# A change to a kernel

A Trainium2 kernel in raw Bass. Each change is traced through the code before it is run; then its result is given, and at the end why.

## The inputs

From the reference program:

~~~python
kernel_name = 'mk_adj_ffn_d1_adj_r2_d35f52'
~~~

The reference program's inputs, by name, type and shape:

~~~text
x: float32 [512, 128]
adj: int32 [512, 512]
L0_gnn_h_neigh: float32 [512, 128]
L0_gnn_Wq: float32 [128, 128]
L0_gnn_bq: float32 [128]
L0_gnn_Wk: float32 [128, 128]
L0_gnn_bk: float32 [128]
L0_gnn_Wv: float32 [128, 128]
L0_gnn_bv: float32 [128]
L0_gnn_Wo: float32 [128, 128]
L0_gnn_bo: float32 [128]
L0_gnn_E: float32 [2, 128]
L0_ffn_route_id: int32 [64]
L0_ffn_Wi: float32 [256, 128]
L0_ffn_bi: float32 [256]
L0_ffn_Wr: float32 [2, 16, 256, 256]
L0_ffn_br: float32 [2, 16, 256]
L0_ffn_Ws: float32 [2, 1, 256, 256]
L0_ffn_bs: float32 [2, 1, 256]
L0_ffn_Wo: float32 [128, 256]
L0_ffn_bo: float32 [128]
~~~

## The kernel

This version passes the check below. Parts that the changes do not touch are left out, as marked.

~~~python
from contextlib import ExitStack
import numpy as np
import concourse.bass as bass
from concourse import mybir
ALU = mybir.AluOpType
ACT = mybir.ActivationFunctionType
F32 = mybir.dt.float32
BF16 = mybir.dt.bfloat16
I32 = mybir.dt.int32
P = 128
N = 512
D = 128
C = N // P
H = 8
DH = D // H
HS = 32
HG = P // HS
G = H // HG
HID = 256
KH = HID // P
L = 2
E = 16
GR = 64
RPG = N // GR
PAIRS = E + C - 1
LAST = PAIRS - C + 1
EPS = 1e-5
NEG = -1e30
FLOOR = -1e15
TINY = 1e-30
MAXBANKS = 3
EXPBANK = 3
OUTBANK = 7
WPARTS = 4
EARLY = {}
LATE = {}
def _columns(table, fields):
    at = 0
    for name, width in fields:
        table[name] = (at, at + width)
        at += width
    return at
EARLY_W = _columns(EARLY, [("ident", P), ("wq", G * P), ("bq", G), ("hnT", N), ("ET", 2),
                           ("wk", G * P), ("bk", G), ("wv", G * P), ("bv", G * P)])
LATE_W = _columns(LATE, [("wo", D), ("bo", D), ("iota", N), ("tile_of", N), ("ones", P), ("row_no", C),
                         ("group_of", C), ("in_group", 1), ("cap", 1), ("wi", HID), ("bi", KH),
                         ("ws", L * KH * HID), ("fwo", KH * D), ("fbo", D)])
def gnn_ffn_kernel(nc, x, early, late, adj, adjT, route_tok, route_row, br, bs, wr, out):
    with ExitStack() as ctx:
        def sb(name, shape, dt=F32):
            return ctx.enter_context(nc.sbuf_tensor(name, shape, dt))
        def sem(name):
            return ctx.enter_context(nc.semaphore(name))
# ... lines 54 to 60 left out
        mask = sb("mask", [P, C, N], BF16)
        maskT = sb("maskT", [P, C, N], BF16)
        ident_b = sb("ident_b", [P, P], BF16)
# ... lines 64 to 68 left out
        xn = sb("xn", [P, C, D])
        xnT = sb("xnT", [P, N])
        msgT = sb("msgT", [P, N])
        qT = sb("qT", [P, G, N])
        kT = sb("kT", [P, G, N])
        qTm = sb("qTm", [P, G, N])
        v = sb("v", [P, C, G * P])
        junk = sb("junk", [P, 2, N], BF16)
        maxima = sb("maxima", [P, G, C, P])
        pT = sb("pT", [P, 2, HG, N])
        oT = sb("oT", [P, N])
        den = sb("den", [P, G, C, HG])
        rden = sb("rden", [P, G, C, HG])
        on = sb("on", [P, C, D])
# ... lines 83 to 89 left out
        route_r = sb("route_r", [P, GR], I32)
        key_r = sb("key_r", [P, GR])
        key_t = sb("key_t", [P, C])
        less = sb("less", [P, C + 1, GR])
        slot_g = sb("slot_g", [P, C])
        slot = sb("slot", [P, C])
        count = sb("count", [P, 1])
        first = sb("first", [P, 1])
        past = sb("past", [P, N])
        pair_r = sb("pair_r", [P, KH, N])
        onehot = sb("onehot", [P, N])
# ... lines 101 to 104 left out
        wsi = sb("wsi", [P, L, KH, HID])
        br_s = sb("br_s", [E, L * HID])
        bs_s = sb("bs_s", [E, L * HID])
        bias = sb("bias", [E, L * HID])
        w = [sb(f"w{l}", [P, E * KH * HID]) for l in range(L)]
        hT = [sb(f"hT{l}", [P, KH, N]) for l in range(L + 1)]
        hs = pT[:, 0, :, :].rearrange("p j (l h) -> p l j h", l=L)
        picked = pT[:, 1, 2:4, :].rearrange("p j n -> p (j n)")[:, 0:3 * KH * P].rearrange(
# ... lines 113 to 115 left out
        ps = ctx.enter_context(nc.psum_tensor("ps", [P, 8, N], F32))
        def e_(name):
            a, b = EARLY[name]
            return ea[:, a:b]
        def l_(name):
            a, b = LATE[name]
            return la[:, a:b]
        ident = e_("ident")
        wq = e_("wq").rearrange("p (g m) -> p g m", g=G)
        wk = e_("wk").rearrange("p (g m) -> p g m", g=G)
        ws = l_("ws").rearrange("p (l k h) -> p l k h", l=L, k=KH)
        fwo = l_("fwo").rearrange("p (k d) -> p k d", k=KH)
        wi = l_("wi")
# ... lines 129 to 135 left out
        w_in = [sem(f"w{l}_in") for l in range(L)]
        out_done = sem("out_done")
        dve_step = sem("dve_step")
        pool_step = sem("pool_step")
        var_ready = sem("var_ready")
        rstd_ready = sem("rstd_ready")
        half_ready = sem("half_ready")
        xn_ready = sem("xn_ready")
        xnT_psum = sem("xnT_psum")
        xnT_ready = sem("xnT_ready")
        msgT_ready = sem("msgT_ready")
        k_psum = sem("k_psum")
        k_ready = sem("k_ready")
        v_psum = sem("v_psum")
        v_ready = sem("v_ready")
        q_psum = sem("q_psum")
        q_ready = sem("q_ready")
        mask_ready = sem("mask_ready")
        maskT_ready = sem("maskT_ready")
        ident_b_ready = sem("ident_b_ready")
        maxima_zero = sem("maxima_zero")
        max_psum = sem("max_psum")
        max_read = sem("max_read")
        exp_psum = sem("exp_psum")
        exp_ready = sem("exp_ready")
# ... lines 161 to 173 left out
        pair_psum = sem("pair_psum")
# ... lines 175 to 183 left out
        bias_ready = sem("bias_ready")
# ... lines 185 to 200 left out
        def _(sp):
            sp.dma_start(xs[:], x.rearrange("(c p) d -> p c d", p=P)).then_inc(x_in, 16)
            sp.dma_start(ea[:], early).then_inc(early_in, 16)
            sp.dma_start(adj_i, adj.rearrange("(c p) n -> p c n", p=P)).then_inc(adj_in, 16)
            sp.dma_start(adjT_i, adjT.rearrange("(c p) n -> p c n", p=P)).then_inc(adjT_in, 16)
            sp.dma_start(route_t[:], route_tok).then_inc(route_in, 16)
            sp.dma_start(route_r[:], route_row.to_broadcast([P, GR])).then_inc(route_in, 16)
            sp.dma_start(la[:], late).then_inc(late_in, 16)
            sp.dma_start(br_s[:], br).then_inc(bias_in, 16)
            sp.dma_start(bs_s[:], bs.to_broadcast([E, L * HID])).then_inc(bias_in, 16)
            part = E // WPARTS * KH * HID
            for l in range(L):
                for n in range(WPARTS):
                    sp.dma_start(w[l][:, n * part:(n + 1) * part],
                                 wr[l, :, n * part:(n + 1) * part]).then_inc(w_in[l], 16)
            sp.wait_ge(res_ready, 1)
            sp.dma_start(out.rearrange("(c p) d -> p c d", p=P), res.rearrange("p (c d) -> p c d", c=C)).then_inc(out_done, 16)
            sp.wait_ge(out_done, 16)
        @block.gpsimd
        def _(pool):
            steps = [0]
            def link(ins):
                steps[0] += 1
                ins.then_inc(pool_step, 1)
                pool.wait_ge(pool_step, steps[0])
            nc.gpsimd.memset(maxima[:], 0.0).then_inc(maxima_zero, 1)
            link(nc.gpsimd.memset(half[:], -0.5))
            pool.wait_ge(var_ready, 1)
            nc.gpsimd.tensor_tensor(rstd[:], var_eps[:], half[:], ALU.pow).then_inc(rstd_ready, 1)
            pool.wait_ge(early_in, 16)
            nc.gpsimd.tensor_copy(ident_b[:], ident).then_inc(ident_b_ready, 1)
            pool.wait_ge(adjT_in, 16)
            for a in range(C):
                nc.gpsimd.tensor_scalar(maskT[:, a, :], adjT_i[:, a, :], 0.0, NEG,
                                        ALU.is_equal, ALU.mult).then_inc(maskT_ready, 1)
            pool.wait_ge(late_in, 16)
            pool.wait_ge(x_in, 16)
            for c in range(C):
                ins = nc.gpsimd.tensor_tensor(x_bo[:, c, :], xs[:, c, :], l_("bo"), ALU.add)
            ins.then_inc(x_bo_ready, 1)
            for l in range(L):
                for k in range(KH):
                    for m in range(KH):
                        cols = slice(m * P, (m + 1) * P)
                        if m == k:
                            ins = nc.gpsimd.tensor_tensor(wsi[:, l, k, cols], ws[:, l, k, cols], ident, ALU.add)
                        else:
                            ins = nc.gpsimd.tensor_copy(wsi[:, l, k, cols], ws[:, l, k, cols])
            ins.then_inc(wsi_ready, 1)
            pool.wait_ge(bias_in, 32)
            nc.gpsimd.tensor_tensor(bias[:], br_s[:], bs_s[:], ALU.add).then_inc(bias_ready, 1)
            pool.wait_ge(slot_ready, 1)
            for c in range(C):
                ins = nc.gpsimd.tensor_scalar(slot_d[:, c, :], ident, slot[:, c:c + 1], None, ALU.mult)
            ins.then_inc(slot_d_ready, 1)
            for c in range(C):
                ins = nc.gpsimd.tensor_scalar(gather[:, c, :], l_("iota"), slot[:, c:c + 1], None, ALU.is_equal)
            ins.then_inc(gather_ready, 1)
            pool.wait_ge(slot_r_ready, 1)
            for c in range(C):
                a = LATE["row_no"][0] + c
                ins = nc.gpsimd.tensor_scalar(scatter[:, c, :], slot_r[:], la[:, a:a + 1], None, ALU.is_equal)
            ins.then_inc(scatter_ready, 1)
            pool.wait_ge(var_ready, 2)
            nc.gpsimd.tensor_tensor(rstd[:], var_eps[:], half[:], ALU.pow).then_inc(rstd_ready, 1)
            pool.wait_ge(x2_ready, 1)
            for c in range(C):
                ins = nc.gpsimd.tensor_tensor(x2_bo[:, c, :], x2[:, c, :], l_("fbo"), ALU.add)
            ins.then_inc(x2_bo_ready, 1)
        @block.scalar
        def _(act):
            act.wait_ge(early_in, 16)
            for g in range(G):
                act.wait_ge(k_psum, g + 1)
                nc.scalar.activation(kT[:, g, :], ps[:, 1 + g, :], ACT.Identity,
                                     bias=e_("bk")[:, g:g + 1]).then_inc(k_ready, 1)
            act.wait_ge(xnT_psum, 1)
            nc.scalar.activation(xnT[:], ps[:, 0, :], ACT.Identity).then_inc(xnT_ready, 1)
            for g in range(G):
                for a in range(C):
                    step = g * C + a
                    if step >= 2:
                        act.wait_ge(pv_done, step - 1)
                    for half_ in range(2):
                        j = 2 * half_
                        act.wait_ge(exp_psum, HG * step + j + 2)
                        nc.scalar.activation(pT[:, step % 2, j:j + 2, :], ps[:, EXPBANK + j:EXPBANK + j + 2, :],
                                             ACT.Exp).then_inc(exp_ready, 1)
                    if g == 1 and a == 0:
                        act.wait_ge(pv_done, C)
                        nc.scalar.activation(oT[:], ps[:, OUTBANK, :], ACT.Identity).then_inc(oT_ready, 1)
                    if g == 1 and a == 1:
                        act.wait_ge(pair_psum, 1)
                        for k in range(KH):
                            ins = nc.scalar.activation(pair_r[:, k, :], ps[:, 1, :], ACT.Identity)
                        ins.then_inc(pair_ready, 1)
                    if g == 1 and a == 2:
                        act.wait_ge(slot_r_psum, 1)
                        nc.scalar.activation(slot_r[:], ps[:, 2, :], ACT.Identity).then_inc(slot_r_ready, 1)
            act.wait_ge(pv_done, G * C)
            act.wait_ge(o_psum, 1)
            nc.scalar.activation(oT[:], ps[:, OUTBANK, :], ACT.Identity).then_inc(oT_ready, 1)
            act.wait_ge(onT_psum, 1)
            nc.scalar.activation(onT[:], ps[:, 0, :], ACT.Identity).then_inc(onT_ready, 1)
            act.wait_ge(zT_psum, 1)
            nc.scalar.activation(zT[:], ps[:, 2, :], ACT.Identity).then_inc(zT_ready, 1)
            act.wait_ge(h0_psum, 1)
            nc.scalar.activation(hT[0][:, 0, :], ps[:, 3, :], ACT.Relu, bias=l_("bi")[:, 0:1]).then_inc(h0_act, 1)
            for l in range(L):
                base = 4 if l == 0 else 0
                for t in range(C):
                    act.wait_ge(pair_done, l * PAIRS + LAST + t)
                    nc.scalar.activation(hs[:, l, t, :], ps[:, base + t, 0:HID], ACT.Relu).then_inc(h_ready, 1)
            for t in range(C):
                act.wait_ge(y_psum, t + 1)
                nc.scalar.activation(y[:, t, :], ps[:, 4 + t, 0:D], ACT.Identity).then_inc(y_ready, 1)
        @block.vector
        def _(dve):
            steps = [0]
            def link(ins):
                steps[0] += 1
                ins.then_inc(dve_step, 1)
                dve.wait_ge(dve_step, steps[0])
            def layernorm(src, dst, n):
                for c in range(C):
                    ins = nc.vector.bn_stats(stats[:, c, :], src[:, c, :])
                link(ins)
                for c in range(C):
                    ins = nc.vector.bn_aggr(mv[:, c, :], stats[:, c, :])
                link(ins)
                nc.vector.tensor_scalar(var_eps[:], mv[:, :, 1], EPS, None, ALU.add).then_inc(var_ready, 1)
                dve.wait_ge(rstd_ready, n)
                for c in range(C):
                    ins = nc.vector.tensor_scalar(dst[:, c, :], src[:, c, :], mv[:, c, 0:1], rstd[:, c:c + 1],
                                                  ALU.subtract, ALU.mult)
                return ins
            dve.wait_ge(early_in, 16)
            a = EARLY["ET"][0] + 1
            nc.vector.tensor_scalar(msgT[:], e_("hnT"), ea[:, a:a + 1], None, ALU.add).then_inc(msgT_ready, 1)
            dve.wait_ge(x_in, 16)
            layernorm(xs, xn, 1).then_inc(xn_ready, 1)
            for g in range(G):
                dve.wait_ge(q_psum, g + 1)
                nc.vector.tensor_scalar(qT[:, g, :], ps[:, 5 + g, :], e_("bq")[:, g:g + 1], DH ** -0.5,
                                        ALU.add, ALU.mult).then_inc(q_ready, 1)
            dve.wait_ge(adj_in, 16)
            link(nc.vector.tensor_scalar(mask[:], adj_i, 0.0, NEG, ALU.is_equal, ALU.mult))
            dve.wait_ge(v_psum, 1)
            for b in range(2):
                ins = nc.vector.tensor_tensor(v[:, 2 * b:2 * b + 2, :], ps[:, 3 + b, :].rearrange("p (a m) -> p a m", a=2),
                                              e_("bv").unsqueeze(1).to_broadcast([P, 2, G * P]), ALU.add)
            ins.then_inc(v_ready, 1)
            dve.wait_ge(maxima_zero, 1)
            def group_max(g):
                u0 = g * (C * HG + 1)
                for c in range(C):
                    for j in range(HG):
                        u = u0 + c * HG + j
                        dve.wait_ge(max_psum, u + 1)
                        if u >= 2:
                            dve.wait_ge(max_read, u - 1)
                        nc.vector.tensor_tensor_reduce(junk[:, u % 2, :], ps[:, u % MAXBANKS, :], mask[:, c, :],
                                                       1.0, FLOOR, ALU.add, ALU.max,
                                                       maxima[:, g, c, HS * j + DH:HS * j + DH + 1]).then_inc(max_read, 1)
                u = u0 + C * HG
                dve.wait_ge(max_psum, u + 1)
                nc.vector.tensor_tensor(qTm[:, g, :], ps[:, u % MAXBANKS, :], qT[:, g, :], ALU.add)\
                    .then_inc(max_read, 1)
            def routing():
                dve.wait_ge(route_in, 32)
                dve.wait_ge(late_in, 16)
                nc.vector.scalar_tensor_tensor(key_r[:], route_r[:], float(GR), l_("iota")[:, 0:GR],
                                               ALU.mult, ALU.add)
                link(nc.vector.scalar_tensor_tensor(key_t[:], route_t[:], float(GR), l_("group_of"),
                                                    ALU.mult, ALU.add))
                for c in range(C):
                    ins = nc.vector.tensor_scalar(less[:, c, :], key_r[:], key_t[:, c:c + 1], None,
                                                  ALU.is_lt, ALU.add, accum_out=slot_g[:, c:c + 1])
                link(ins)
                nc.vector.tensor_scalar(slot[:], slot_g[:], float(RPG), l_("in_group"),
                                        ALU.mult, ALU.add).then_inc(slot_ready, 1)
                link(nc.vector.tensor_scalar(less[0:PAIRS, C, :], route_r[0:PAIRS, :], l_("row_no")[0:PAIRS, 0:1], None,
                                             ALU.is_le, ALU.add, accum_out=count[0:PAIRS, :]))
                link(nc.vector.tensor_scalar(first[0:PAIRS, :], count[0:PAIRS, :], float(RPG), l_("cap")[0:PAIRS, :],
                                             ALU.mult, ALU.min))
                nc.vector.tensor_scalar(past[0:PAIRS, :], l_("iota")[0:PAIRS, :], first[0:PAIRS, :], None,
                                        ALU.is_ge).then_inc(past_ready, 1)
            def pair_table():
                dve.wait_ge(pair_ready, 1)
                nc.vector.scalar_tensor_tensor(onehot[0:E, :], pair_r[0:E, 0, :], l_("row_no")[0:E, 0:1],
                                               l_("tile_of")[0:E, :], ALU.subtract, ALU.is_equal)\
                    .then_inc(onehot_ready, 1)
                numbers = l_("iota")[0:1, 0:PAIRS]
                link(nc.vector.tensor_scalar(turn[:, 0, :], numbers, pair_r[0:1, 0, P:P + 1], None, ALU.is_ge))
                link(nc.vector.scalar_tensor_tensor(turn[:, 1, :], numbers, pair_r[0:1, 0, 2 * P:2 * P + 1],
                                                    turn[:, 0, :], ALU.is_ge, ALU.add))
                link(nc.vector.scalar_tensor_tensor(turn[:, 2, :], numbers, pair_r[0:1, 0, 3 * P:3 * P + 1],
                                                    turn[:, 1, :], ALU.is_ge, ALU.add))
                nc.vector.tensor_tensor(table[:, 0, :], numbers, turn[:, 2, :], ALU.subtract).then_inc(table_ready, 1)
                nc.vector.tensor_copy(table[:, 1, :], turn[:, 2, :]).then_inc(table_ready, 1)
            def normalize(g):
                dve.wait_ge(o_psum, g + 1)
                o = ps[:, OUTBANK, :].rearrange("p (c j m) -> p c j m", c=C, j=HG)
                link(nc.vector.tensor_scalar(den[:, g], o[:, :, :, DH], TINY, None, ALU.max))
                link(nc.vector.reciprocal(rden[:, g], den[:, g]))
                on_g = on[:].rearrange("p c (g j d) -> p g c j d", g=G, j=HG)[:, g]
                for c in range(C):
                    ins = nc.vector.tensor_tensor(on_g[:, c], o[:, c, :, 0:DH],
                                                  rden[:, g, c].unsqueeze(2).to_broadcast([P, HG, DH]), ALU.mult)
                ins.then_inc(on_ready, 1)
# ... lines 411 to 428 left out
            def turned(l, t):
                base = 4 if l == 0 else 0
                dve.wait_ge(h_turned, l * C + t + 1)
                nc.vector.tensor_copy(hT[l + 1][:, :, t * P:(t + 1) * P],
                                      ps[:, base + t, HID:2 * HID].rearrange("p (k s) -> p k s", k=KH))\
                    .then_inc(hT_ready, 1)
            dve.wait_ge(table_ready, 2)
            for l in range(L):
                for i in range(PAIRS):
                    n = l * PAIRS + i
                    if l > 0 and i < C:
                        turned(l - 1, i)
                        dve.wait_ge(hT_ready, (l - 1) * C + i + 1)
                    if n >= 3:
                        dve.wait_ge(pair_done, n - 2)
                    t = dve.value_load(table[0:1, 1, i:i + 1], min_val=0, max_val=C - 1)
                    nc.vector.scalar_tensor_tensor(picked[:, n % 3], pair_r[:, :, bass.ds(t * P, P)], float(i),
                                                   hT[l][:, :, bass.ds(t * P, P)], ALU.is_equal, ALU.mult)\
                        .then_inc(picked_ready, 1)
            for t in range(C):
                turned(L - 1, t)
            dve.wait_ge(out_psum, 1)
            dve.wait_ge(x2_bo_ready, 1)
            nc.vector.tensor_tensor(res, ps[:, 0, :],
                                    x2_bo[:].rearrange("p c d -> p (c d)"), ALU.add).then_inc(res_ready, 1)
        @block.tensor
        def _(pe):
            def mm(o, a, b, start=True, stop=True, pos=None):
                return nc.tensor.matmul(o, a, b, start=start, stop=stop, skip_group_check=True, tile_position=pos)
            pe.wait_ge(msgT_ready, 1)
            for g in range(G):
                mm(ps[:, 1 + g, :], wk[:, g, :], msgT[:]).then_inc(k_psum, 1)
            for a in range(C):
                ins = mm(ps[:, 3 + a // 2, (a % 2) * G * P:(a % 2 + 1) * G * P], msgT[:, a * P:(a + 1) * P], e_("wv"))
            ins.then_inc(v_psum, 1)
            pe.wait_ge(xn_ready, 1)
            for c in range(C):
                ins = nc.tensor.transpose(ps[:, 0, c * P:(c + 1) * P], xn[:, c, :], ident)
            ins.then_inc(xnT_psum, 1)
            pe.wait_ge(xnT_ready, 1)
            for g in range(G):
                mm(ps[:, 5 + g, :], wq[:, g, :], xnT[:]).then_inc(q_psum, 1)
            def rows(j):
                return slice(HS * j, HS * (j + 1))
            def score_rows(g, c):
                for j in range(HG):
                    u = g * (C * HG + 1) + c * HG + j
                    if u >= MAXBANKS:
                        pe.wait_ge(max_read, u - MAXBANKS + 1)
                    mm(ps[:, u % MAXBANKS, :], qT[rows(j), g, c * P:(c + 1) * P], kT[rows(j), g, :],
                       pos=(HS * j, 0)).then_inc(max_psum, 1)
            def turn_maxima(g):
                u = g * (C * HG + 1) + C * HG
                pe.wait_ge(max_read, u)
                for c in range(C):
                    ins = nc.tensor.transpose(ps[:, u % MAXBANKS, c * P:(c + 1) * P], maxima[:, g, c, :], ident)
                ins.then_inc(max_psum, 1)
            def score_cols(g, a):
                step = g * C + a
                for j in range(HG):
                    if step >= 1:
                        pe.wait_ge(exp_ready, 2 * (step - 1) + j // 2 + 1)
                    mm(ps[:, EXPBANK + j, :], ident_b[:], maskT[:, a, :], stop=False)
                for j in range(HG):
                    mm(ps[:, EXPBANK + j, :], kT[rows(j), g, a * P:(a + 1) * P], qTm[rows(j), g, :],
                       start=False, pos=(HS * j, 0)).then_inc(exp_psum, 1)
            def add_values(g, a):
                step = g * C + a
                pe.wait_ge(exp_ready, 2 * step + 2)
                if g > 0 and a == 0:
                    pe.wait_ge(on_ready, g)
                for j in range(HG):
                    ins = mm(ps[rows(j), OUTBANK, :], v[:, a, g * P + HS * j:g * P + HS * (j + 1)], pT[:, step % 2, j, :],
                             start=(a == 0), stop=(a == C - 1), pos=(0, HS * j))
                ins.then_inc(pv_done, 1)
            def turn_outputs(g):
                pe.wait_ge(oT_ready, g + 1)
                for c in range(C):
                    ins = nc.tensor.transpose(ps[:, OUTBANK, c * P:(c + 1) * P], oT[:, c * P:(c + 1) * P], ident)
                ins.then_inc(o_psum, 1)
            pe.wait_ge(k_ready, G)
            pe.wait_ge(q_ready, G)
            for c in range(C):
                score_rows(0, c)
            turn_maxima(0)
            pe.wait_ge(max_read, C * HG + 1)
            pe.wait_ge(ident_b_ready, 1)
            pe.wait_ge(v_ready, 1)
            for a in range(C):
                pe.wait_ge(maskT_ready, a + 1)
                score_cols(0, a)
                if a >= 1:
                    add_values(0, a - 1)
                score_rows(1, a)
            add_values(0, C - 1)
            turn_maxima(1)
            pe.wait_ge(max_read, 2 * (C * HG + 1))
            score_cols(1, 0)
            turn_outputs(0)
            pe.wait_ge(past_ready, 1)
            mm(ps[:, 1, :], l_("ones")[0:PAIRS, :], past[0:PAIRS, :]).then_inc(pair_psum, 1)
            pe.wait_ge(slot_d_ready, 1)
            for c in range(C):
                ins = mm(ps[:, 2, c * P:(c + 1) * P], l_("ones"), slot_d[:, c, :])
# ... lines 533 to 549 left out
            ins.then_inc(attn_psum, 1)
            def acc(l, t):
                return ps[:, (4 if l == 0 else 0) + t, :]
            def add_bias(l):
                for t in range(C):
                    mm(acc(l, t)[:, 0:HID], onehot[0:E, t * P:(t + 1) * P], bias[:, l * HID:(l + 1) * HID], stop=False)
            def add_shared(l, t):
                for k in range(KH):
                    mm(acc(l, t)[:, 0:HID], hT[l][:, k, t * P:(t + 1) * P], wsi[:, l, k, :], start=False, stop=False)
            def turn_window(l, t):
                pe.wait_ge(h_ready, l * C + t + 1)
                for k in range(KH):
                    ins = nc.tensor.transpose(acc(l, t)[:, HID + k * P:HID + (k + 1) * P],
                                              hs[:, l, t, k * P:(k + 1) * P], ident)
                ins.then_inc(h_turned, 1)
            def add_pair(l, i):
                n = l * PAIRS + i
                e = pe.value_load(table[0:1, 0, i:i + 1], min_val=0, max_val=E - 1)
                t = pe.value_load(table[0:1, 1, i:i + 1], min_val=0, max_val=C - 1)
                pe.wait_ge(picked_ready, n + 1)
                flat = ps[:, 4 * (1 - l):4 * (2 - l), :].rearrange("p b n -> p (b n)")
                for k in range(KH):
                    ins = mm(flat[:, bass.ds(t * N, HID)], picked[:, n % 3, k, :],
                             w[l][:, bass.ds(e * (KH * HID) + k * HID, HID)], start=False, stop=(k == KH - 1))
                ins.then_inc(pair_done, 1)
            pe.wait_ge(onehot_ready, 1)
            pe.wait_ge(bias_ready, 1)
            add_bias(0)
            pe.wait_ge(z_ready, 1)
# ... lines 579 to 607 left out
            def out_window(t):
                pe.wait_ge(hT_ready, (L - 1) * C + t + 1)
                for k in range(KH):
                    ins = mm(ps[:, 4 + t, 0:D], hT[L][:, k, t * P:(t + 1) * P], fwo[:, k, :], start=(k == 0), stop=(k == KH - 1))
                ins.then_inc(y_psum, 1)
# ... lines 613 to 620 left out
            ins.then_inc(out_psum, 1)
def _pack(table, width, parts):
    packed = np.zeros((P, width), np.float32)
    for name, a in parts.items():
        lo, hi = table[name]
        packed[:, lo:hi] = a
    return packed
def _head_columns(a):
    wide = np.zeros((a.shape[0], G * HG, HS), a.dtype)
    wide[:, :, :DH] = a.reshape(a.shape[0], G * HG, DH)
    return wide.reshape(a.shape[0], G * P)
def _head_bias(b, at_maximum):
    wide = np.zeros((G * HG, HS), b.dtype)
    wide[:, :DH] = b.reshape(G * HG, DH)
    wide[:, DH] = at_maximum
    return wide.reshape(G * P)
def kernel(x, adj, L0_gnn_h_neigh, L0_gnn_Wq, L0_gnn_bq, L0_gnn_Wk, L0_gnn_bk, L0_gnn_Wv, L0_gnn_bv, L0_gnn_Wo,
           L0_gnn_bo, L0_gnn_E, L0_ffn_route_id, L0_ffn_Wi, L0_ffn_bi, L0_ffn_Wr, L0_ffn_br, L0_ffn_Ws, L0_ffn_bs,
           L0_ffn_Wo, L0_ffn_bo):
    import concourse.bacc as bacc
    from concourse.bass_utils import run_bass_kernel_spmd
    to = np.asarray
    rows = np.arange(P, dtype=np.float32)[:, None]
    cols = np.arange(N, dtype=np.float32)[None, :]
    early = _pack(EARLY, EARLY_W, {
        "ident": np.eye(P, dtype=np.float32),
        "wq": _head_columns(to(L0_gnn_Wq).T), "bq": _head_bias(to(L0_gnn_bq), 0).reshape(G, P).T,
        "hnT": to(L0_gnn_h_neigh).T, "ET": to(L0_gnn_E).T,
        "wk": _head_columns(to(L0_gnn_Wk).T), "bk": _head_bias(to(L0_gnn_bk), -1).reshape(G, P).T,
        "wv": _head_columns(to(L0_gnn_Wv).T), "bv": _head_bias(to(L0_gnn_bv), 1)[None, :],
    })
    late = _pack(LATE, LATE_W, {
        "wo": to(L0_gnn_Wo).T, "bo": to(L0_gnn_bo)[None, :],
        "iota": cols, "tile_of": cols // P, "ones": np.ones((P, P), np.float32),
        "row_no": rows + P * np.arange(C, dtype=np.float32), "in_group": rows % RPG,
        "group_of": rows // RPG + P // RPG * np.arange(C, dtype=np.float32),
        "cap": np.where(rows < E, 2.0 * N, (rows - E + 1) * P),
        "wi": to(L0_ffn_Wi).T, "bi": to(L0_ffn_bi).reshape(KH, P).T,
        "ws": to(L0_ffn_Ws)[:, 0].transpose(2, 0, 1).reshape(KH, P, L, HID).transpose(1, 2, 0, 3).reshape(P, -1),
        "fwo": to(L0_ffn_Wo).T.reshape(KH, P, D).transpose(1, 0, 2).reshape(P, KH * D),
        "fbo": to(L0_ffn_bo)[None, :],
    })
    route = to(L0_ffn_route_id)
    adj = to(adj)
    arrays = {
        "x": to(x), "early": early, "late": late, "adj": adj, "adjT": adj.T,
        "route_tok": np.repeat(route, RPG).reshape(C, P).T, "route_row": route[None, :],
        "br": to(L0_ffn_br).transpose(1, 0, 2).reshape(E, L * HID),
        "bs": to(L0_ffn_bs).reshape(1, L * HID),
        "wr": to(L0_ffn_Wr).transpose(0, 3, 1, 2).reshape(L, KH, P, E, HID).transpose(0, 2, 3, 1, 4).reshape(L, P, -1),
    }
    nc = bacc.Bacc("TRN2", target_bir_lowering=False, num_devices=1)
    given, args = {}, []
    for name, a in arrays.items():
        given[f"in_{name}"] = np.ascontiguousarray(a)
        args.append(nc.dram_tensor(f"in_{name}", a.shape, mybir.dt.from_np(a.dtype), kind="ExternalInput").ap())
    out = nc.dram_tensor("out", (N, D), F32, kind="ExternalOutput").ap()
    gnn_ffn_kernel(nc, *args, out)
    return run_bass_kernel_spmd(nc, [given], core_ids=[0]).results[0]["out"]
~~~

## The check

Each version is built for the chip and then run in the instruction-level simulator with its race detector on. The run must end, and the outputs must be finite and agree with the reference within bounds. A version can fail by a data race, a semaphore race, a deadlock, NaN or inf, wrong values, a read of memory that it has not written, or a refusal by the build. The simulator fills memory that was never written with NaN and refuses most reads of bytes that still belong to an earlier tile. The race detector takes semaphore waits and drains, with what follows from them, as order. Queue order serves between TensorE's matmuls and transposes, except in the row-tile case below; on another engine it does not order a compute instruction's write after an earlier compute instruction's read, whatever the distance. It also counts as data races, when nothing orders them, two engines on one PSUM bank and 32-partition quadrant, reads included; two matmuls from different row tiles of one tiling mode into one bank and quadrant; and two Pool instructions in which different Q7 cores both read or both write the same 16 partitions, the cores being counted from each operand's start partition. A wait on an engine's compute instruction covers its earlier compute instructions. Most reads of SBUF or PSUM bytes last written under another tensor's name are refused, padding included.

## Change 1, to the kernel above

~~~diff
--- before.py
+++ after.py
@@ -7,6 +7,7 @@
 F32 = mybir.dt.float32
 BF16 = mybir.dt.bfloat16
 I32 = mybir.dt.int32
+F32R = mybir.dt.float32r
 P = 128
 N = 512
 D = 128
@@ -28,6 +29,9 @@
 NEG = -1e30
 FLOOR = -1e15
 TINY = 1e-30
+BLOCKS = ((0, 0), (0, 1), (1, 0), (1, 1))
+MROW = len(BLOCKS) * DH
+SROWS = 96
 MAXBANKS = 3
 EXPBANK = 3
 OUTBANK = 7
@@ -40,8 +44,8 @@
         table[name] = (at, at + width)
         at += width
     return at
-EARLY_W = _columns(EARLY, [("ident", P), ("wq", G * P), ("bq", G), ("hnT", N), ("ET", 2),
-                           ("wk", G * P), ("bk", G), ("wv", G * P), ("bv", G * P)])
+EARLY_W = _columns(EARLY, [("ident", P), ("wq", D), ("bq", 1), ("hnT", N), ("ET", 2),
+                           ("wk", D), ("bk", 1), ("wv", G * P), ("bv", G * P)])
 LATE_W = _columns(LATE, [("wo", D), ("bo", D), ("iota", N), ("tile_of", N), ("ones", P), ("row_no", C),
                          ("group_of", C), ("in_group", 1), ("cap", 1), ("wi", HID), ("bi", KH),
                          ("ws", L * KH * HID), ("fwo", KH * D), ("fbo", D)])
@@ -69,12 +73,12 @@
         xn = sb("xn", [P, C, D])
         xnT = sb("xnT", [P, N])
         msgT = sb("msgT", [P, N])
-        qT = sb("qT", [P, G, N])
-        kT = sb("kT", [P, G, N])
-        qTm = sb("qTm", [P, G, N])
+        q_part = sb("q_part", [P, 2, N], F32R)
+        k_part = sb("k_part", [P, 2, N], F32R)
+        m_part = sb("m_part", [HG * C, G, 2, P], F32R)
         v = sb("v", [P, C, G * P])
         junk = sb("junk", [P, 2, N], BF16)
-        maxima = sb("maxima", [P, G, C, P])
+        maxima = sb("maxima", [P, G, HG, C])
         pT = sb("pT", [P, 2, HG, N])
         oT = sb("oT", [P, N])
         den = sb("den", [P, G, C, HG])
@@ -105,8 +109,11 @@
         wsi = sb("wsi", [P, L, KH, HID])
         br_s = sb("br_s", [E, L * HID])
         bs_s = sb("bs_s", [E, L * HID])
-        bias = sb("bias", [E, L * HID])
-        w = [sb(f"w{l}", [P, E * KH * HID]) for l in range(L)]
+        bias = sb("bias", [P, L * HID])
+        with nc.sbuf_tensor("q_stack", [P, H, N], F32R) as q_stack, nc.sbuf_tensor("k_stack", [P, H, N], F32R) as k_stack:
+            pass
+        w = [sb("w1", [P, E * KH * HID])]
+        w.insert(0, sb("w0", [P, E * KH * HID]))
         hT = [sb(f"hT{l}", [P, KH, N]) for l in range(L + 1)]
         hs = pT[:, 0, :, :].rearrange("p j (l h) -> p l j h", l=L)
         picked = pT[:, 1, 2:4, :].rearrange("p j n -> p (j n)")[:, 0:3 * KH * P].rearrange(
@@ -121,8 +128,6 @@
             a, b = LATE[name]
             return la[:, a:b]
         ident = e_("ident")
-        wq = e_("wq").rearrange("p (g m) -> p g m", g=G)
-        wk = e_("wk").rearrange("p (g m) -> p g m", g=G)
         ws = l_("ws").rearrange("p (l k h) -> p l k h", l=L, k=KH)
         fwo = l_("fwo").rearrange("p (k d) -> p k d", k=KH)
         wi = l_("wi")
@@ -139,21 +144,28 @@
         pool_step = sem("pool_step")
         var_ready = sem("var_ready")
         rstd_ready = sem("rstd_ready")
-        half_ready = sem("half_ready")
         xn_ready = sem("xn_ready")
         xnT_psum = sem("xnT_psum")
         xnT_ready = sem("xnT_ready")
         msgT_ready = sem("msgT_ready")
         k_psum = sem("k_psum")
-        k_ready = sem("k_ready")
         v_psum = sem("v_psum")
         v_ready = sem("v_ready")
         q_psum = sem("q_psum")
-        q_ready = sem("q_ready")
         mask_ready = sem("mask_ready")
         maskT_ready = sem("maskT_ready")
         ident_b_ready = sem("ident_b_ready")
-        maxima_zero = sem("maxima_zero")
+        stack_rows = sem("stack_rows")
+        k_stacked = sem("k_stacked")
+        q_stacked = sem("q_stacked")
+        m_psum = sem("m_psum")
+        m_high = sem("m_high")
+        m_low = sem("m_low")
+        m_stacked = sem("m_stacked")
+        k_high = sem("k_high")
+        k_low = sem("k_low")
+        q_high = sem("q_high")
+        q_low = sem("q_low")
         max_psum = sem("max_psum")
         max_read = sem("max_read")
         exp_psum = sem("exp_psum")
@@ -209,10 +221,32 @@
             sp.dma_start(br_s[:], br).then_inc(bias_in, 16)
             sp.dma_start(bs_s[:], bs.to_broadcast([E, L * HID])).then_inc(bias_in, 16)
             part = E // WPARTS * KH * HID
-            for l in range(L):
-                for n in range(WPARTS):
-                    sp.dma_start(w[l][:, n * part:(n + 1) * part],
-                                 wr[l, :, n * part:(n + 1) * part]).then_inc(w_in[l], 16)
+            def load_weights(l, n):
+                sp.dma_start(w[l][:, n * part:(n + 1) * part], wr[l, :, n * part:(n + 1) * part]).then_inc(w_in[l], 16)
+            def stack(dst, src, side, signal):
+                for n, parts in enumerate(BLOCKS):
+                    sp.dma_start(dst[n * DH:(n + 1) * DH, :, :].bitcast(F32),
+                                 src[:, parts[side], :].bitcast(F32)).then_inc(signal, 16)
+            load_weights(0, 0)
+            sp.wait_ge(k_high, 1)
+            sp.wait_ge(k_low, 1)
+            stack(k_stack, k_part, 1, k_stacked)
+            sp.wait_ge(q_high, 1)
+            sp.wait_ge(q_low, 1)
+            stack(q_stack, q_part, 0, q_stacked)
+            load_weights(0, 1)
+            load_weights(0, 2)
+            for g in range(G):
+                sp.wait_ge(m_high, g + 1)
+                sp.wait_ge(m_low, g + 1)
+                for n in range(2):
+                    sp.dma_start(q_stack[MROW + n:MROW + n + 1, g * HG:(g + 1) * HG, :].bitcast(F32),
+                                 m_part[:, g, n, :].bitcast(F32)).then_inc(m_stacked, 16)
+                if g == 0:
+                    load_weights(0, 3)
+            sp.wait_ge(exp_psum, G * C * 2)
+            for n in range(WPARTS):
+                load_weights(1, n)
             sp.wait_ge(res_ready, 1)
             sp.dma_start(out.rearrange("(c p) d -> p c d", p=P), res.rearrange("p (c d) -> p c d", c=C)).then_inc(out_done, 16)
             sp.wait_ge(out_done, 16)
@@ -223,10 +257,14 @@
                 steps[0] += 1
                 ins.then_inc(pool_step, 1)
                 pool.wait_ge(pool_step, steps[0])
-            nc.gpsimd.memset(maxima[:], 0.0).then_inc(maxima_zero, 1)
             link(nc.gpsimd.memset(half[:], -0.5))
+            nc.gpsimd.memset(q_stack[MROW:SROWS, :, :].bitcast(F32), 0.0).then_inc(stack_rows, 1)
+            pool.wait_ge(stack_rows, 1)
             pool.wait_ge(var_ready, 1)
             nc.gpsimd.tensor_tensor(rstd[:], var_eps[:], half[:], ALU.pow).then_inc(rstd_ready, 1)
+            pool.wait_ge(rstd_ready, 1)
+            nc.gpsimd.memset(k_stack[MROW:SROWS, :, :].bitcast(F32), -1.0).then_inc(stack_rows, 1)
+            pool.wait_ge(stack_rows, 2)
             pool.wait_ge(early_in, 16)
             nc.gpsimd.tensor_copy(ident_b[:], ident).then_inc(ident_b_ready, 1)
             pool.wait_ge(adjT_in, 16)
@@ -248,7 +286,9 @@
                             ins = nc.gpsimd.tensor_copy(wsi[:, l, k, cols], ws[:, l, k, cols])
             ins.then_inc(wsi_ready, 1)
             pool.wait_ge(bias_in, 32)
-            nc.gpsimd.tensor_tensor(bias[:], br_s[:], bs_s[:], ALU.add).then_inc(bias_ready, 1)
+            link(nc.gpsimd.memset(bias[:], 0.0))
+            nc.gpsimd.tensor_tensor(bias[0:E, :], br_s[:], bs_s[:], ALU.add).then_inc(bias_ready, 1)
+            pool.wait_ge(bias_ready, 1)
             pool.wait_ge(slot_ready, 1)
             for c in range(C):
                 ins = nc.gpsimd.tensor_scalar(slot_d[:, c, :], ident, slot[:, c:c + 1], None, ALU.mult)
@@ -270,12 +310,18 @@
         @block.scalar
         def _(act):
             act.wait_ge(early_in, 16)
-            for g in range(G):
-                act.wait_ge(k_psum, g + 1)
-                nc.scalar.activation(kT[:, g, :], ps[:, 1 + g, :], ACT.Identity,
-                                     bias=e_("bk")[:, g:g + 1]).then_inc(k_ready, 1)
+            act.wait_ge(k_psum, 1)
+            nc.scalar.activation(k_part[:, 0, :], ps[:, 1, :], ACT.Identity, bias=e_("bk")).then_inc(k_high, 1)
             act.wait_ge(xnT_psum, 1)
             nc.scalar.activation(xnT[:], ps[:, 0, :], ACT.Identity).then_inc(xnT_ready, 1)
+            act.wait_ge(q_psum, 1)
+            nc.scalar.activation(q_part[:, 0, :], ps[:, 2, :], ACT.Identity, bias=e_("bq")).then_inc(q_high, 1)
+            def maxima_high(g):
+                act.wait_ge(m_psum, g + 1)
+                u = g * (C * HG + 1) + C * HG
+                nc.scalar.activation(m_part[:, g, 0, :], ps[0:HG * C, u % MAXBANKS, 0:P], ACT.Identity)\
+                    .then_inc(m_high, 1)
+            maxima_high(0)
             for g in range(G):
                 for a in range(C):
                     step = g * C + a
@@ -283,9 +329,11 @@
                         act.wait_ge(pv_done, step - 1)
                     for half_ in range(2):
                         j = 2 * half_
-                        act.wait_ge(exp_psum, HG * step + j + 2)
+                        act.wait_ge(exp_psum, 2 * step + half_ + 1)
                         nc.scalar.activation(pT[:, step % 2, j:j + 2, :], ps[:, EXPBANK + j:EXPBANK + j + 2, :],
-                                             ACT.Exp).then_inc(exp_ready, 1)
+                                             ACT.Exp, scale=DH ** -0.5).then_inc(exp_ready, 1)
+                    if g == 0 and a == C - 1:
+                        maxima_high(1)
                     if g == 1 and a == 0:
                         act.wait_ge(pv_done, C)
                         nc.scalar.activation(oT[:], ps[:, OUTBANK, :], ACT.Identity).then_inc(oT_ready, 1)
@@ -339,10 +387,13 @@
             nc.vector.tensor_scalar(msgT[:], e_("hnT"), ea[:, a:a + 1], None, ALU.add).then_inc(msgT_ready, 1)
             dve.wait_ge(x_in, 16)
             layernorm(xs, xn, 1).then_inc(xn_ready, 1)
-            for g in range(G):
-                dve.wait_ge(q_psum, g + 1)
-                nc.vector.tensor_scalar(qT[:, g, :], ps[:, 5 + g, :], e_("bq")[:, g:g + 1], DH ** -0.5,
-                                        ALU.add, ALU.mult).then_inc(q_ready, 1)
+            def low_part(bank, bias_, part, signal):
+                nc.vector.scalar_tensor_tensor(part[:, 1, :], ps[:, bank, :], bias_, part[:, 0, :].bitcast(F32),
+                                               ALU.add, ALU.subtract).then_inc(signal, 1)
+            dve.wait_ge(k_high, 1)
+            low_part(1, e_("bk"), k_part, k_low)
+            dve.wait_ge(q_high, 1)
+            low_part(2, e_("bq"), q_part, q_low)
             dve.wait_ge(adj_in, 16)
             link(nc.vector.tensor_scalar(mask[:], adj_i, 0.0, NEG, ALU.is_equal, ALU.mult))
             dve.wait_ge(v_psum, 1)
@@ -350,22 +401,22 @@
                 ins = nc.vector.tensor_tensor(v[:, 2 * b:2 * b + 2, :], ps[:, 3 + b, :].rearrange("p (a m) -> p a m", a=2),
                                               e_("bv").unsqueeze(1).to_broadcast([P, 2, G * P]), ALU.add)
             ins.then_inc(v_ready, 1)
-            dve.wait_ge(maxima_zero, 1)
             def group_max(g):
                 u0 = g * (C * HG + 1)
                 for c in range(C):
                     for j in range(HG):
                         u = u0 + c * HG + j
-                        dve.wait_ge(max_psum, u + 1)
-                        if u >= 2:
-                            dve.wait_ge(max_read, u - 1)
-                        nc.vector.tensor_tensor_reduce(junk[:, u % 2, :], ps[:, u % MAXBANKS, :], mask[:, c, :],
+                        n = g * C * HG + c * HG + j
+                        dve.wait_ge(max_psum, n + 1)
+                        if n >= 2:
+                            dve.wait_ge(max_read, n - 1)
+                        nc.vector.tensor_tensor_reduce(junk[:, n % 2, :], ps[:, u % MAXBANKS, :], mask[:, c, :],
                                                        1.0, FLOOR, ALU.add, ALU.max,
-                                                       maxima[:, g, c, HS * j + DH:HS * j + DH + 1]).then_inc(max_read, 1)
+                                                       maxima[:, g, j, c:c + 1]).then_inc(max_read, 1)
                 u = u0 + C * HG
-                dve.wait_ge(max_psum, u + 1)
-                nc.vector.tensor_tensor(qTm[:, g, :], ps[:, u % MAXBANKS, :], qT[:, g, :], ALU.add)\
-                    .then_inc(max_read, 1)
+                dve.wait_ge(m_high, g + 1)
+                nc.vector.tensor_tensor(m_part[:, g, 1, :], ps[0:HG * C, u % MAXBANKS, 0:P],
+                                        m_part[:, g, 0, :].bitcast(F32), ALU.subtract).then_inc(m_low, 1)
             def routing():
                 dve.wait_ge(route_in, 32)
                 dve.wait_ge(late_in, 16)
@@ -379,16 +430,16 @@
                 link(ins)
                 nc.vector.tensor_scalar(slot[:], slot_g[:], float(RPG), l_("in_group"),
                                         ALU.mult, ALU.add).then_inc(slot_ready, 1)
-                link(nc.vector.tensor_scalar(less[0:PAIRS, C, :], route_r[0:PAIRS, :], l_("row_no")[0:PAIRS, 0:1], None,
-                                             ALU.is_le, ALU.add, accum_out=count[0:PAIRS, :]))
-                link(nc.vector.tensor_scalar(first[0:PAIRS, :], count[0:PAIRS, :], float(RPG), l_("cap")[0:PAIRS, :],
+                link(nc.vector.tensor_scalar(less[:, C, :], route_r[:, :], l_("row_no")[:, 0:1], None,
+                                             ALU.is_le, ALU.add, accum_out=count[:, :]))
+                link(nc.vector.tensor_scalar(first[:, :], count[:, :], float(RPG), l_("cap")[:, :],
                                              ALU.mult, ALU.min))
-                nc.vector.tensor_scalar(past[0:PAIRS, :], l_("iota")[0:PAIRS, :], first[0:PAIRS, :], None,
+                nc.vector.tensor_scalar(past[:, :], l_("iota")[:, :], first[:, :], None,
                                         ALU.is_ge).then_inc(past_ready, 1)
             def pair_table():
                 dve.wait_ge(pair_ready, 1)
-                nc.vector.scalar_tensor_tensor(onehot[0:E, :], pair_r[0:E, 0, :], l_("row_no")[0:E, 0:1],
-                                               l_("tile_of")[0:E, :], ALU.subtract, ALU.is_equal)\
+                nc.vector.scalar_tensor_tensor(onehot[:], pair_r[:, 0, :], l_("row_no")[:, 0:1],
+                                               l_("tile_of"), ALU.subtract, ALU.is_equal)\
                     .then_inc(onehot_ready, 1)
                 numbers = l_("iota")[0:1, 0:PAIRS]
                 link(nc.vector.tensor_scalar(turn[:, 0, :], numbers, pair_r[0:1, 0, P:P + 1], None, ALU.is_ge))
@@ -456,8 +507,7 @@
             def mm(o, a, b, start=True, stop=True, pos=None):
                 return nc.tensor.matmul(o, a, b, start=start, stop=stop, skip_group_check=True, tile_position=pos)
             pe.wait_ge(msgT_ready, 1)
-            for g in range(G):
-                mm(ps[:, 1 + g, :], wk[:, g, :], msgT[:]).then_inc(k_psum, 1)
+            mm(ps[:, 1, :], e_("wk"), msgT[:]).then_inc(k_psum, 1)
             for a in range(C):
                 ins = mm(ps[:, 3 + a // 2, (a % 2) * G * P:(a % 2 + 1) * G * P], msgT[:, a * P:(a + 1) * P], e_("wv"))
             ins.then_inc(v_psum, 1)
@@ -466,39 +516,41 @@
                 ins = nc.tensor.transpose(ps[:, 0, c * P:(c + 1) * P], xn[:, c, :], ident)
             ins.then_inc(xnT_psum, 1)
             pe.wait_ge(xnT_ready, 1)
-            for g in range(G):
-                mm(ps[:, 5 + g, :], wq[:, g, :], xnT[:]).then_inc(q_psum, 1)
-            def rows(j):
-                return slice(HS * j, HS * (j + 1))
+            mm(ps[:, 2, :], e_("wq"), xnT[:]).then_inc(q_psum, 1)
             def score_rows(g, c):
                 for j in range(HG):
                     u = g * (C * HG + 1) + c * HG + j
-                    if u >= MAXBANKS:
-                        pe.wait_ge(max_read, u - MAXBANKS + 1)
-                    mm(ps[:, u % MAXBANKS, :], qT[rows(j), g, c * P:(c + 1) * P], kT[rows(j), g, :],
-                       pos=(HS * j, 0)).then_inc(max_psum, 1)
+                    n = g * C * HG + c * HG + j
+                    if g > 0 and c * HG + j < MAXBANKS:
+                        pe.wait_ge(m_low, g)
+                    if n >= MAXBANKS:
+                        pe.wait_ge(max_read, n - MAXBANKS + 1)
+                    h = g * HG + j
+                    mm(ps[:, u % MAXBANKS, :], q_stack[0:SROWS, h, c * P:(c + 1) * P], k_stack[0:SROWS, h, :])\
+                        .then_inc(max_psum, 1)
             def turn_maxima(g):
                 u = g * (C * HG + 1) + C * HG
-                pe.wait_ge(max_read, u)
-                for c in range(C):
-                    ins = nc.tensor.transpose(ps[:, u % MAXBANKS, c * P:(c + 1) * P], maxima[:, g, c, :], ident)
-                ins.then_inc(max_psum, 1)
+                pe.wait_ge(max_read, (g + 1) * C * HG)
+                nc.tensor.transpose(ps[0:HG * C, u % MAXBANKS, 0:P], maxima[:, g].rearrange("p j c -> p (j c)"),
+                                    ident).then_inc(m_psum, 1)
             def score_cols(g, a):
                 step = g * C + a
-                for j in range(HG):
+                for pair in range(2):
                     if step >= 1:
-                        pe.wait_ge(exp_ready, 2 * (step - 1) + j // 2 + 1)
-                    mm(ps[:, EXPBANK + j, :], ident_b[:], maskT[:, a, :], stop=False)
-                for j in range(HG):
-                    mm(ps[:, EXPBANK + j, :], kT[rows(j), g, a * P:(a + 1) * P], qTm[rows(j), g, :],
-                       start=False, pos=(HS * j, 0)).then_inc(exp_psum, 1)
+                        pe.wait_ge(exp_ready, 2 * (step - 1) + pair + 1)
+                    for j in (2 * pair, 2 * pair + 1):
+                        mm(ps[:, EXPBANK + j, :], ident_b[:], maskT[:, a, :], stop=False)
+                    for j in (2 * pair, 2 * pair + 1):
+                        ins = mm(ps[:, EXPBANK + j, :], k_stack[0:SROWS, g * HG + j, a * P:(a + 1) * P],
+                                 q_stack[0:SROWS, g * HG + j, :], start=False)
+                    ins.then_inc(exp_psum, 1)
             def add_values(g, a):
                 step = g * C + a
                 pe.wait_ge(exp_ready, 2 * step + 2)
                 if g > 0 and a == 0:
                     pe.wait_ge(on_ready, g)
                 for j in range(HG):
-                    ins = mm(ps[rows(j), OUTBANK, :], v[:, a, g * P + HS * j:g * P + HS * (j + 1)], pT[:, step % 2, j, :],
+                    ins = mm(ps[HS * j:HS * (j + 1), OUTBANK, :], v[:, a, g * P + HS * j:g * P + HS * (j + 1)], pT[:, step % 2, j, :],
                              start=(a == 0), stop=(a == C - 1), pos=(0, HS * j))
                 ins.then_inc(pv_done, 1)
             def turn_outputs(g):
@@ -506,27 +558,31 @@
                 for c in range(C):
                     ins = nc.tensor.transpose(ps[:, OUTBANK, c * P:(c + 1) * P], oT[:, c * P:(c + 1) * P], ident)
                 ins.then_inc(o_psum, 1)
-            pe.wait_ge(k_ready, G)
-            pe.wait_ge(q_ready, G)
+            pe.wait_ge(stack_rows, 2)
+            pe.wait_ge(k_stacked, 16 * len(BLOCKS))
+            pe.wait_ge(q_stacked, 16 * len(BLOCKS))
+            pe.wait_ge(q_low, 1)
             for c in range(C):
                 score_rows(0, c)
             turn_maxima(0)
-            pe.wait_ge(max_read, C * HG + 1)
+            score_rows(1, 0)
             pe.wait_ge(ident_b_ready, 1)
             pe.wait_ge(v_ready, 1)
+            pe.wait_ge(m_stacked, 2 * 16)
             for a in range(C):
                 pe.wait_ge(maskT_ready, a + 1)
                 score_cols(0, a)
                 if a >= 1:
                     add_values(0, a - 1)
-                score_rows(1, a)
+                if a + 1 < C:
+                    score_rows(1, a + 1)
             add_values(0, C - 1)
             turn_maxima(1)
-            pe.wait_ge(max_read, 2 * (C * HG + 1))
+            pe.wait_ge(m_stacked, 2 * 2 * 16)
             score_cols(1, 0)
             turn_outputs(0)
             pe.wait_ge(past_ready, 1)
-            mm(ps[:, 1, :], l_("ones")[0:PAIRS, :], past[0:PAIRS, :]).then_inc(pair_psum, 1)
+            mm(ps[:, 1, :], l_("ones"), past[:]).then_inc(pair_psum, 1)
             pe.wait_ge(slot_d_ready, 1)
             for c in range(C):
                 ins = mm(ps[:, 2, c * P:(c + 1) * P], l_("ones"), slot_d[:, c, :])
@@ -552,7 +608,7 @@
                 return ps[:, (4 if l == 0 else 0) + t, :]
             def add_bias(l):
                 for t in range(C):
-                    mm(acc(l, t)[:, 0:HID], onehot[0:E, t * P:(t + 1) * P], bias[:, l * HID:(l + 1) * HID], stop=False)
+                    mm(acc(l, t)[:, 0:HID], onehot[:, t * P:(t + 1) * P], bias[:, l * HID:(l + 1) * HID], stop=False)
             def add_shared(l, t):
                 for k in range(KH):
                     mm(acc(l, t)[:, 0:HID], hT[l][:, k, t * P:(t + 1) * P], wsi[:, l, k, :], start=False, stop=False)
@@ -625,14 +681,16 @@
         lo, hi = table[name]
         packed[:, lo:hi] = a
     return packed
+def _by_d(a):
+    return a.reshape(H, DH, *a.shape[1:]).swapaxes(0, 1).reshape(a.shape)
 def _head_columns(a):
     wide = np.zeros((a.shape[0], G * HG, HS), a.dtype)
     wide[:, :, :DH] = a.reshape(a.shape[0], G * HG, DH)
     return wide.reshape(a.shape[0], G * P)
-def _head_bias(b, at_maximum):
+def _head_bias(b):
     wide = np.zeros((G * HG, HS), b.dtype)
     wide[:, :DH] = b.reshape(G * HG, DH)
-    wide[:, DH] = at_maximum
+    wide[:, DH] = 1
     return wide.reshape(G * P)
 def kernel(x, adj, L0_gnn_h_neigh, L0_gnn_Wq, L0_gnn_bq, L0_gnn_Wk, L0_gnn_bk, L0_gnn_Wv, L0_gnn_bv, L0_gnn_Wo,
            L0_gnn_bo, L0_gnn_E, L0_ffn_route_id, L0_ffn_Wi, L0_ffn_bi, L0_ffn_Wr, L0_ffn_br, L0_ffn_Ws, L0_ffn_bs,
@@ -644,10 +702,10 @@
     cols = np.arange(N, dtype=np.float32)[None, :]
     early = _pack(EARLY, EARLY_W, {
         "ident": np.eye(P, dtype=np.float32),
-        "wq": _head_columns(to(L0_gnn_Wq).T), "bq": _head_bias(to(L0_gnn_bq), 0).reshape(G, P).T,
+        "wq": _by_d(to(L0_gnn_Wq)).T, "bq": _by_d(to(L0_gnn_bq))[:, None],
         "hnT": to(L0_gnn_h_neigh).T, "ET": to(L0_gnn_E).T,
-        "wk": _head_columns(to(L0_gnn_Wk).T), "bk": _head_bias(to(L0_gnn_bk), -1).reshape(G, P).T,
-        "wv": _head_columns(to(L0_gnn_Wv).T), "bv": _head_bias(to(L0_gnn_bv), 1)[None, :],
+        "wk": _by_d(to(L0_gnn_Wk)).T, "bk": _by_d(to(L0_gnn_bk))[:, None],
+        "wv": _head_columns(to(L0_gnn_Wv).T), "bv": _head_bias(to(L0_gnn_bv))[None, :],
     })
     late = _pack(LATE, LATE_W, {
         "wo": to(L0_gnn_Wo).T, "bo": to(L0_gnn_bo)[None, :],
~~~

### Trace

1. Hunks in order.
- Constants: F32R, BLOCKS, MROW = 64, SROWS = 96.
- EARLY: `wq`, `wk` shrink to 128 columns, `bq`, `bk` to one.
- Buffers: `qT`, `kT`, `qTm` go. `q_part`, `k_part`, `m_part` come, and `maxima` becomes [128,2,4,4].
- `bias` grows to 128 partitions. `q_stack` and `k_stack` are opened and closed before `w1`, then `w0`.
- Semaphores: several replaced.
- SP: stacking DMAs are added, and the w1 loads move behind `exp_psum`.
- Pool: memsets of stack rows 64..95 and of `bias`.
- ACT: high parts, `maxima_high`, scale inside Exp.
- DVE: low parts, new counts for `max_psum`/`max_read`, routing on 128 partitions.
- PE: one projection each for k and q, K = 96 score matmuls, new waits.
- Host: `_by_d` reorders rows as d*8+h.

2. Aliased space. `q_stack` and `k_stack` take 8*512*4 = 16384 bytes each, 32768 together. `w1` is 16*2*256*4 = 32768 bytes and is the first tensor opened after both close, so a stack allocator puts it on exactly those bytes, with `w0` beyond. Can w1 data land on live stacks? `sp.wait_ge(exp_psum, G * C * 2)` asks for 16. Each `score_cols` increments twice over 8 steps, so 16 means the last pair of step 7. All `score_rows` matmuls are earlier on PE, and the Trainium skill's TensorE page says matmuls complete in program order. The stack writers were waited for by PE (`stack_rows`, `k_stacked`, `q_stacked`, `m_stacked`), so they are ordered too. The calls for steps 5 to 7 are in left-out lines.

3. Who writes rows 0..95? The four block DMAs write 0..63 in each stack. Pool writes 64..95, zeros for q and -1 for k. PE waits `stack_rows` 2, `k_stacked` 64 and `q_stacked` 64 before the first read. The source [128,512] runs d then h, and the destination [16,8,512] runs d, h, n: 65536 elements each, in the same order. Both partition sides use dim 0 only. Both sides are bitcast to F32, so the HWDGE DMA makes no cast.

4. Maxima rows. `m_part[:, g, n, :]` is [16,128] with row j*4+c; the destination [1,4,512] is j, then c*128+p. Both hold 2048 elements in matching order. Does the g=0 DMA race with reads of the zeros in heads 0..3? SP waits `m_high` 1, ACT waited `m_psum` 1, and the transpose follows all `score_rows(0, c)`. PE then reads only heads 4..7 until `m_stacked` 32. For g=1, the DMA follows the second transpose, and `score_cols(1, 0)` waits 64. Neither threshold can be met by the other group's DMAs, because the g=1 ones depend on PE having passed 32.

5. Score banks, u = 17g + 4c + j, n = 16g + 4c + j. Group 0: n=3 reuses bank 0 after `max_read` 1. The transpose at u=16 uses bank 1 after `max_read` 16. Group 1: n=16 goes to bank 2 (u=17), whose last reader was n=14. The loop wait is only 14, but the transpose's wait for 16 already covers it. n=18 is u=19, bank 1, where `maxima_high` and DVE read: `pe.wait_ge(m_low, g)` holds the first three, and m_low follows m_high. n=19 is u=20, bank 2, after `max_read` 17, which is n=16. The last, n=31, is u=32, bank 2. The final transpose is u=33, bank 0, and its readers finish before SP's DMA and hence before `m_stacked` 64. DVE's junk wait at n=16 is 15, which covers n=14.

6. Early banks. k sits in 1, v in 3 and 4, xnT in 0, q in 2. Before `score_rows(0, 0)`, xnT was read (`xnT_ready`), bank 1 was read by both engines (SP waited k_high and k_low before the DMAs behind `k_stacked`), and bank 2 is covered by `q_low`. Banks 3 and 4 are reused only after `v_ready`. ACT and DVE never meet in a bank, as DVE waits on the high part.

7. Exp. Each pair waits `exp_ready` 2(step-1)+pair+1; ACT waits 2*step+half+1. Step 0: 1 and 2. Step 4: 9 and 10. Step 7: 15 and 16. PE rewrites banks 3 and 4 while ACT reads 5 and 6, so banks differ. The mask matmul and K = 96 matmuls all sit at row 0.

8. Deadlock? ACT at `maxima_high(1)` needs PE's second transpose, which needs `pv` of step 3 (exp_ready 8, already given) and `max_read` 32. DVE in `group_max(0)` waits `m_high` 1, and ACT needs only `m_psum`. SP waits in the order those are produced. DVE's call order is left out; `m_low` and all max reads come from the printed bodies, with no backward need seen there.

9. Pool cores. The `q_stack` memset starts at partition 64, so core numbering differs from its neighbours. The preceding memset is linked, `pool.wait_ge(stack_rows, 1)` follows, and the k memset is fenced by `rstd_ready` 1 and `stack_rows` 2. The `bias` memset is linked before the 16-row add, and that add is waited on.

10. Values. q·k is the sum of all four high/low products, so precision stays near fp32. Rows 64 and 65 against -1 subtract the maximum. Scale 0.25 moves into Exp, after the subtraction. A masked row gives about -1e30 + 1e15, then exp 0, and TINY guards. No infinity arises.

11. Routing on 128 rows: at row 19, count*8 = 512 and cap = 4*128 = 512, so iota up to 511 gives `past` 0; later rows likewise. The matmul over 128 rows adds nothing. `onehot` rows past 16 meet zero bias, and every source partition was written.

12. Operand legality. ACT and DVE write F32R tiles from PSUM in 4-byte elements; each DVE instruction has one PSUM input. The stacks reach the F32R matmul through bitcast F32 writes. Would the build want a rounded producer? The Trainium skill does not say. The data parts were rounded at their ACT and DVE writes, and 0 and -1 are exact.

13. Weighing: no certain fault is found. The riskiest access is w1's load over the stacks, closed by `sp.wait_ge(exp_psum, G * C * 2)`. Residual risk lies in the builder's view of F32R and of unequal DMA shapes. The forecast is a pass.

Verdict before the run: it passes the check (chance of passing: 77 in 100).

### Result

The version passed the check.

## Why change 1 passed

A near version failed with a data race:

~~~text
RaceCondition: Serialization hazard (Pool instruction with Q7 core 4 writing SBUF partitions 64-79 then Pool instruction with Q7 core 0 writing SBUF partitions 64-79): the earlier instruction is Pool instruction #7 and engine Pool is only synchronized with Pool instructions through #5 when the current instruction issues; two Q7 cores both reading, or both writing, the same 16 SBUF partitions at the same time can corrupt data and hang the Pool engine (seen on trn2 hardware). Make the Pool engine wait for the earlier instruction's completion before it issues the current one.
Earlier instruction:
[cut]
~~~

From that version to this one (the hunks that bear on the fault; 3 others are left out):

~~~diff
--- before.py
+++ after.py
@@ -259,8 +259,11 @@
                 pool.wait_ge(pool_step, steps[0])
             link(nc.gpsimd.memset(half[:], -0.5))
+            nc.gpsimd.memset(q_stack[MROW:SROWS, :, :].bitcast(F32), 0.0).then_inc(stack_rows, 1)
+            pool.wait_ge(stack_rows, 1)
             pool.wait_ge(var_ready, 1)
             nc.gpsimd.tensor_tensor(rstd[:], var_eps[:], half[:], ALU.pow).then_inc(rstd_ready, 1)
-            nc.gpsimd.memset(q_stack[MROW:SROWS, :, :].bitcast(F32), 0.0).then_inc(stack_rows, 1)
+            pool.wait_ge(rstd_ready, 1)
             nc.gpsimd.memset(k_stack[MROW:SROWS, :, :].bitcast(F32), -1.0).then_inc(stack_rows, 1)
+            pool.wait_ge(stack_rows, 2)
             pool.wait_ge(early_in, 16)
             nc.gpsimd.tensor_copy(ident_b[:], ident).then_inc(ident_b_ready, 1)
~~~

The pass holds chiefly on Pool. `q_stack[MROW:SROWS, :, :]` and `k_stack[MROW:SROWS, :, :]` start at partition 64, so core 0 writes 64-79, while in the neighbouring Pool instructions that start at 0 core 4 does. The deciding rule is in the message: two Q7 cores both writing the same 16 partitions need a completion wait between the instructions. It does not matter that the tensors differ.

In the near version the `q_stack` memset came directly after the `rstd` pow, with no wait on that pow. The message names core 4 then core 0 on 64-79, and its instruction text is cut here. In the printed lines the `half` memset is linked, so this pow is the only instruction starting at 0 that stands unwaited before a memset starting at 64.

The passing version puts the `q_stack` memset behind the linked `half` memset and follows it with `pool.wait_ge(stack_rows, 1)`. It places `pool.wait_ge(rstd_ready, 1)` between the pow and the `k_stack` memset, and `pool.wait_ge(stack_rows, 2)` before the `ident_b` copy. Every change of start partition there is fenced on both sides.

In the kernel before the change the printed Pool operands start at partition 0, so no differing core maps met there.

On a chip. No chip run of this version is shown, and a pass in the simulator leaves that open.

The trace in hindsight. The forecast was right. Step 9 decided it: it noted that a start at 64 changes the core numbering and named all three fences, `stack_rows` 1, `rstd_ready` 1 and `stack_rows` 2. Step 2 rested on left-out lines for the score calls of steps 5 to 7, and step 8 for DVE's call order. The pass settles, for this check, the doubts in step 12 on F32R operands fed by bitcast writes and step 13 on unequal DMA shapes.

To carry over. When a Pool instruction whose operand starts at a partition other than 0 is added beside ones that start at 0, check for a completion wait both before and after it, even where the tensors differ.
